# A change to a kernel

A Trainium2 kernel in raw Bass. Each change is traced through the code before it is run; then its result is given, and at the end why.

## The inputs

From the reference program:

~~~python
kernel_name = 'mk_adj_preln_d2_adj_512_bb5bd6'
~~~

The reference program's inputs, by name, type and shape:

~~~text
x: float32 [64, 256, 512]
adj: float32 [64, 256, 256]
L0_gnn_Wq_w: float32 [512, 512]
L0_gnn_Wq_b: float32 [512]
L0_gnn_Wk_w: float32 [512, 512]
L0_gnn_Wk_b: float32 [512]
L0_gnn_Wv_w: float32 [512, 512]
L0_gnn_Wv_b: float32 [512]
L1_gnn_W: float32 [512, 512]
L1_gnn_b: float32 [512]
~~~

## The kernel

This version passes the check below. Parts that the changes do not touch are left out, as marked.

~~~python
import concourse.bass as bass
from concourse import mybir
from contextlib import ExitStack
B, N, D = 64, 256, 512
P = 128
NT = N // P
DC = D // P
HD = D // 2
EPS = 1e-5
def gnn_program(nc, x, adj, wq, bq, wk, bk, wv, bv, w, b, out):
    fp32, f32r = mybir.dt.float32, mybir.dt.float32r
    ALU, ACT, AX = mybir.AluOpType, mybir.ActivationFunctionType, mybir.AxisListType
    ctx = ExitStack()
    with ctx:
        def sb(name, shape, dt=fp32):
            return ctx.enter_context(nc.sbuf_tensor(name, shape, dt))
        def sem(name):
            return ctx.enter_context(nc.semaphore(name))
        def sems(name, n=2):
            return [sem(f"{name}{k}") for k in range(n)]
        m_hi, m_lo = sb("m_hi", [P, DC, D], f32r), sb("m_lo", [P, DC, D], f32r)
        with nc.sbuf_tensor("wt", [P, 7, 2, HD + 2], fp32) as wt:
            pass
        wt_lo, wt_hi = sb("wt_lo", [P, 7, 2, HD + 2], f32r), sb("wt_hi", [P, 7, 2, HD + 2], f32r)
        c_cols = sb("c_cols", [P, 4, 2, 2])
        w_hi, w_lo = sb("w_hi", [P, DC, D], f32r), sb("w_lo", [P, DC, D], f32r)
# ... lines 27 to 35 left out
        adj_in = sb("adj_in", [P, NT, N])
        adj_blocks = sb("adj_blocks", [P, NT, N])
        dn_row = sb("dn_row", [P, N])
# ... lines 39 to 41 left out
        h_dram = nc.dram_tensor("h_scratch", (N, D), fp32, kind="Internal").ap()
        h_blocks, ht = sb("h_blocks", [P, DC, N]), sb("ht", [P, DC, N])
        ht_hi, ht_lo = sb("ht_hi", [P, DC, N], f32r), sb("ht_lo", [P, DC, N], f32r)
# ... lines 45 to 47 left out
        g_hi, g_lo = sb("g_hi", [P, DC, N], f32r), sb("g_lo", [P, DC, N], f32r)
        adjt = sb("adjt", [P, NT, N])
        e = sb("e", [P, NT, N])
        p = sb("p", [P, NT, N])
        p_hi, p_lo = sb("p_hi", [P, NT, N], f32r), sb("p_lo", [P, NT, N], f32r)
        with nc.sbuf_tensor("v", [P, NT, 2, HD + 2], fp32) as v:
            pass
        v_lo, v_hi = sb("v_lo", [P, NT, 2, HD + 2], f32r), sb("v_hi", [P, NT, 2, HD + 2], f32r)
# ... lines 56 to 59 left out
        hat_hi, hat_lo = sb("hat_hi", [P, NT, N], f32r), sb("hat_lo", [P, NT, N], f32r)
        h1_hi, h1_lo = sb("h1_hi", [P, NT, D], f32r), sb("h1_lo", [P, NT, D], f32r)
        z_hi, z_lo = sb("z_hi", [P, DC, N], f32r), sb("z_lo", [P, DC, N], f32r)
# ... lines 63 to 67 left out
        adj_kept, unused_a = sb("adj_kept", [P, NT, N]), sb("unused_a", [P, NT, N])
# ... lines 69 to 79 left out
        ps = ctx.enter_context(nc.psum_tensor("ps", [P, 8, 512], fp32))
        G, Z, O1 = 0, 2, 4
        HT = (2, 4)
        O, O_LAST = (6, 2), (6, 0)
        VA, VB, VC, VD = 4, 5, 6, 7
# ... lines 85 to 88 left out
        B11, T3, B21, B22, T1, T2, T4 = range(7)
        S1, S2, S3, S4 = range(4)
        V1, V2, V3, V4, V5, V6, V7 = range(7)
# ... lines 92 to 99 left out
        w_hi_ready, w_lo_ready = sem("w_hi_ready"), sem("w_lo_ready")
# ... lines 101 to 115 left out
        ht_done, ht_hi_ready, ht_lo_ready = sems("ht_done"), sems("ht_hi_ready"), sems("ht_lo_ready")
        vk_ready = sems("vk_ready")
        g_done, g_hi_ready, g_lo_ready = sems("g_done"), sems("g_hi_ready"), sems("g_lo_ready")
        v_done, v_hi_ready, v_lo_ready = sems("v_done", 7), sems("v_hi_ready", 3), sems("v_lo_ready", 3)
        v_p1_ready, v_p5_ready, v_u2_ready, v_u3_ready = (
            sem("v_p1_ready"), sem("v_p5_ready"), sem("v_u2_ready"), sem("v_u3_ready"))
        v12_ready, v21_ready, v22_ready = sem("v12_ready"), sem("v21_ready"), sem("v22_ready")
        ht_sum_ready, ht_sum_hi_ready, ht_sum_lo_ready = (
            sem("ht_sum_ready"), sem("ht_sum_hi_ready"), sem("ht_sum_lo_ready"))
        s_done, e_ready, p_ready = sems("s_done"), sems("e_ready"), sems("p_ready")
        p_hi_ready, p_lo_ready = sems("p_hi_ready"), sems("p_lo_ready")
        rinv_ready, o_done = sems("rinv_ready"), sems("o_done")
        xb_ready, x1_ready = sem("xb_ready"), sems("x1_ready")
        hat_hi_ready, hat_ready, hat_lo_ready = sem("hat_hi_ready"), sem("hat_ready"), sem("hat_lo_ready")
        h1_ready, h1_lo_ready = sems("h1_ready"), sems("h1_lo_ready")
        z_done, z_hi_ready, z_lo_ready = sems("z_done"), sems("z_hi_ready"), sems("z_lo_ready")
        s_sum_ready, sd_ready, x1b_ready = sem("s_sum_ready"), sem("sd_ready"), sems("x1b_ready")
        o1_done, y_ready = sems("o1_done"), sems("y_ready")
        block = ctx.enter_context(nc.Block())
        def load_blocks(sp, graph):
            rows = graph.rearrange("(i r t q j) -> q r t i j", i=N // 32, r=32, t=NT, q=P // 32, j=32)
            for q in range(P // 32):
                sp.dma_start(adj_blocks[q * 32:(q + 1) * 32].rearrange("r t (i j) -> r t i j", j=32),
                             rows[q]).then_inc(blocks_loaded, 16)
        def load_h_blocks(sp):
            rows = h_dram.rearrange("(g r) (c q j) -> q r c g j", r=32, c=DC, q=P // 32, j=32)
            for q in range(P // 32):
                sp.dma_start(h_blocks[q * 32:(q + 1) * 32].rearrange("r c (g j) -> r c g j", j=32),
                             rows[q]).then_inc(h_blocks_loaded, 16)
        def halves(row):
            return row.rearrange("p (a n) -> p a n", a=2)
        def steps(eng, step):
            step(0, prev=False, main=False, ahead=True)
            step(1, prev=False, main=True, ahead=True)
            step(2, prev=True, main=True, ahead=True, older=False)
            step(3, prev=True, main=True, ahead=True, third=True)
            with eng.Fori(4, B - 1) as this:
                step(this, prev=True, main=True, ahead=True)
            step(B - 1, prev=True, main=True, ahead=True, second=False)
            step(B, prev=True, main=True, ahead=False, second=False)
            step(B + 1, prev=True, main=False, ahead=False, second=False)
        @block.sync
        def _(sp):
# ... lines 159 to 164 left out
            load_blocks(sp, adj.rearrange("g n m -> (g n m)")[0:N * N])
            sp.dma_start(w_in[:], w.rearrange("(c p) d -> p c d", p=P)).then_inc(w_loaded, 16)
            adj_flat, x_flat = adj.rearrange("g n m -> (g n m)"), x.rearrange("g n d -> (g n d)")
            def load_x(this):
                x_second = x_flat[bass.ds(sp.snap((this + 1) * (N * D)), N * D)]
                sp.dma_start(x_in[:], x_second.rearrange("(t p d) -> p t d", p=P, d=D)).then_inc(x_loaded, 16)
            def load_adj(this):
                adj_next = adj_flat[bass.ds(sp.snap(this * (N * N)), N * N)]
                sp.wait_ge(rsum_ready, this)
                sp.dma_start(adj_in[:], adj_next.rearrange("(t p n) -> p t n", p=P, n=N)).then_inc(adj_loaded, 16)
            def load_xb(this):
                x_this = x_flat[bass.ds(sp.snap((this - 1) * (N * D)), N * D)]
# ... lines 177 to 179 left out
            def step(this, prev, main, ahead, older=True, second=True, third=False):
                if prev and not older:
                    load_xb(this)
                if prev and ahead:
# ... lines 184 to 190 left out
                if prev and older:
                    for t in range(NT):
                        sp.wait_ge(y_ready[t], this - 2)
                        sp.dma_start(out[this - 3, t * P:(t + 1) * P, :], y[:, t, :]).then_inc(stored, 16)
                if main and ahead and not third:
                    load_adj(this)
                if prev and ahead:
# ... lines 198 to 218 left out
                if main and ahead:
                    sp.wait_ge(adjt_ready, this)
                    load_blocks(sp, adj_flat[bass.ds(sp.snap(this * (N * N)), N * N)])
# ... lines 222 to 226 left out
            sp.wait_ge(y_ready[0], B)
            sp.dma_start(out[B - 1, 0:P, :], y[:, 0, :]).then_inc(stored, 16)
            for a in range(2):
                sp.wait_ge(y_ready[1], B + a)
                sp.dma_start(out[B - 1, P:2 * P, a * HD:(a + 1) * HD], y[:, 1, a * HD:(a + 1) * HD]).then_inc(stored, 16)
            sp.wait_ge(stored, B * 16 * NT + 16)
        @block.gpsimd
        def _(pool):
# ... lines 235 to 258 left out
            def ht_sums(this):
# ... lines 260 to 263 left out
                pool.tensor_tensor(ht_sum[:, S3], a11, a21, ALU.subtract).then_inc(ht_sum_ready, 1)
                pool.wait_ge(ht_sum_ready, 4 * this - 3)
                pool.tensor_tensor(ht_sum[:, S2], ht_sum[:, S1], a11, ALU.subtract).then_inc(ht_sum_ready, 1)
                pool.wait_ge(ht_sum_ready, 4 * this - 1)
                pool.tensor_tensor(ht_sum[:, S4], a12, ht_sum[:, S2], ALU.subtract).then_inc(ht_sum_ready, 1)
            def ht_sums_low_half(this, k):
                pair = slice(2 * k, 2 * k + 2)
                pool.wait_ge(ht_sum_ready, 4 * this)
                pool.wait_ge(ht_sum_hi_ready, 2 * this - 1 + k)
                pool.tensor_tensor(ht_sum_lo[:, pair], ht_sum[:, pair], ht_sum_hi[:, pair].bitcast(fp32),
                                   ALU.subtract).then_inc(ht_sum_lo_ready, 1)
# ... lines 275 to 277 left out
            def diagonal_ones(graph, behind_ht_low):
                pool.wait_ge(adjt_ready, graph)
                pool.wait_ge(p_ready[1], graph)
                if behind_ht_low:
                    pool.wait_ge(ht_lo_ready[1], graph + 1)
# ... lines 283 to 286 left out
            def hat_low(graph, older):
                pool.wait_ge(hat_hi_ready, graph)
                if older:
                    pool.wait_ge(z_done[1], graph - 1)
                pool.tensor_tensor(hat_lo[:], adjt[:], hat_hi[:].bitcast(fp32), ALU.subtract).then_inc(hat_lo_ready, 1)
            def step(this, prev, main, ahead, older=True, second=True, third=False):
# ... lines 293 to 313 left out
                if main and prev:
# ... lines 315 to 321 left out
                    else:
                        pool.wait_ge(h1_lo_ready[1], this - 1)
                    x_with_bias(this)
                if ahead and not main:
# ... lines 326 to 331 left out
                if main and not prev:
                    x_power(this + 1)
                    pool.wait_ge(w_loaded, 16)
                    pool.tensor_copy(w_hi[:], w_in[:]).then_inc(w_hi_ready, 1)
# ... lines 336 to 339 left out
                if main and ahead:
                    pool.wait_ge(v_done[V3], this)
                    if prev and not older:
                        pool.wait_ge(ht_lo_ready[1], this + 1)
# ... lines 344 to 347 left out
        @block.scalar
        def _(act):
# ... lines 350 to 358 left out
            def m_high():
                for c in range(DC):
                    act.wait_ge(m_done, c + 1)
                    act.activation(m_hi[:, c, :], ps[:, W_BANKS[c], :], ACT.Copy).then_inc(m_hi_ready, 1)
# ... lines 363 to 367 left out
            def wt_high():
                act.wait_ge(c_cols_ready, 1)
                act.activation(wt_hi[:, B11:B21 + 1:2, :, HD:HD + 2], c_cols[:, 0:2], ACT.Copy)
                act.activation(wt_hi[:, T2:T4 + 1, :, HD:HD + 2], c_cols[:, 2:4], ACT.Copy).then_inc(wt_hi_ready, 1)
                for block in (B11, T2, T1, T4, B21, T3, B22):
                    if block == B11:
                        act.wait_ge(wvt_kept[0], 2)
                    elif block in (B21, B22):
                        act.wait_ge(wvt_kept[1], 2)
                    else:
                        act.wait_ge(t_ready, {T1: 1, T2: 2, T3: 3, T4: 4}[block])
                    act.activation(wt_hi[:, block, :, 0:HD], wt[:, block, :, 0:HD], ACT.Copy).then_inc(wt_hi_ready, 1)
            def keep_p1(this):
                act.wait_ge(v_done[V1], this)
                act.activation(v_p1[:], ps[:, VA, 0:HD + 2], ACT.Copy).then_inc(v_p1_ready, 1)
            def keep_p5(this):
                act.wait_ge(v_done[V5], this)
                act.activation(v_p5[:], ps[:, VC, 0:HD], ACT.Copy).then_inc(v_p5_ready, 1)
            def ht_sums_high(this):
                for k in range(2):
                    pair = slice(2 * k, 2 * k + 2)
                    act.wait_ge(ht_sum_ready, 4 * this - 1 + k)
                    act.activation(ht_sum_hi[:, pair], ht_sum[:, pair], ACT.Copy).then_inc(ht_sum_hi_ready, 1)
            def g_high(j, this):
                act.wait_ge(g_done[j], this)
                for m in range(2 * j, 2 * j + 2):
                    last = act.activation(g_hi[:, m, :], ps[:, G + j, m % 2 * N:m % 2 * N + N],
# ... lines 395 to 422 left out
            def z_high(graph):
                for j in range(2):
                    act.wait_ge(z_done[j], graph)
                    act.activation(z_hi[:, 2 * j:2 * j + 2, :].rearrange("p c n -> p (c n)"),
                                   ps[:, Z + j, :], ACT.Copy).then_inc(z_hi_ready[j], 1)
            def hat_high(this):
                act.wait_ge(hat_ready, this)
                act.activation(hat_hi[:], adjt[:], ACT.Copy).then_inc(hat_hi_ready, 1)
            def step(this, prev, main, ahead, older=True, second=True, third=False):
                if main and prev and not older:
                    ht_sums_high(this)
                if main and ahead and prev:
# ... lines 435 to 447 left out
                if prev:
                    if main and not older:
                        keep_p1(this)
                    for t in range(NT):
# ... lines 452 to 454 left out
                        act.activation(h1_hi[:, t, :], x1[:, t, :], ACT.Relu, scale=sc_1[:, t:t + 1],
                                       bias=nb_1[:, t:t + 1]).then_inc(h1_ready[t], 1)
# ... lines 457 to 463 left out
                if main:
# ... lines 465 to 473 left out
                    act.wait_ge(v_done[V2], this)
                    act.activation(v_hi[:, 0, 0, 0:HD], ps[:, VA, 0:HD], ACT.Copy).then_inc(v_hi_ready[0], 1)
# ... lines 476 to 484 left out
                    act.activation(v_hi[:, 0, 1, 0:HD], v[:, 0, 1, 0:HD], ACT.Copy).then_inc(v_hi_ready[1], 1)
                if ahead and not main:
# ... lines 487 to 490 left out
                    for j in range(2):
                        act.wait_ge(ht_ready[j], this + 1)
                        act.activation(ht_hi[:, 2 * j:2 * j + 2, :].rearrange("p c n -> p (c n)"),
                                       ht[:, 2 * j:2 * j + 2, :].rearrange("p c n -> p (c n)"),
                                       ACT.Copy).then_inc(ht_hi_ready[j], 1)
# ... lines 496 to 500 left out
                if prev and older and (ahead or not main):
                    z_high(this - 1)
                if main:
                    act.wait_ge(v21_ready, this)
                    act.wait_ge(v22_ready, this)
                    act.activation(v_hi[:, 1, :, 0:HD], v[:, 1, :, 0:HD], ACT.Copy).then_inc(v_hi_ready[2], 1)
                    if second and prev and older:
                        x_squares(this + 2)
                    for t in range(NT):
                        act.wait_ge(s_done[t], this)
                        act.wait_ge(vk_ready[t], this)
                        act.activation(e[:, t, :], ps[:, G + t, 0:N], ACT.Exp,
                                       bias=vk[:, t:t + 1]).then_inc(e_ready[t], 1)
                    for t in range(NT):
                        act.wait_ge(p_ready[t], this)
                        act.activation(p_hi[:, t, :], p[:, t, :], ACT.Copy).then_inc(p_hi_ready[t], 1)
                if main and not ahead:
                    z_high(this - 1)
                if main and ahead:
                    for j in range(2):
                        act.wait_ge(*((ht_ready[j], this + 1) if prev else (ht_done[j], this + 1)))
                        act.activation(ht_hi[:, 2 * j:2 * j + 2, :].rearrange("p c n -> p (c n)"),
                                       ht[:, 2 * j:2 * j + 2, :].rearrange("p c n -> p (c n)") if prev
                                       else ps[:, HT[1] + j, :],
                                       ACT.Copy).then_inc(ht_hi_ready[j], 1)
                if main and not prev:
                    hat_high(this)
                    act.wait_ge(ht_sum_ready, 4 * this)
                    for j in range(2):
                        act.wait_ge(ht_lo_ready[j], this + 1)
# ... lines 531 to 536 left out
        @block.vector
        def _(dve):
            dve.memset(ones[:], 1.0).then_inc(consts_ready, 1)
            dve.wait_ge(consts_ready, 1)
            dve.tensor_copy(v_hi[:, :, 0, HD:HD + 2], ones[:, 0:2 * NT].rearrange("p (t a) -> p t a", t=NT))
            dve.tensor_scalar(v_lo[:, :, 0, HD:HD + 2], ones[:, 0:2 * NT].rearrange("p (t a) -> p t a", t=NT),
# ... lines 543 to 559 left out
            def m_low():
                for c in range(DC):
                    dve.wait_ge(m_hi_ready, c + 1)
                    dve.tensor_tensor(m_lo[:, c, :], ps[:, W_BANKS[c], :], m_hi[:, c, :].bitcast(fp32),
# ... lines 564 to 575 left out
            def wt_sums():
                def half(block):
                    return wt[:, block, :, 0:HD]
                dve.wait_ge(wvt_kept[0], 2)
                dve.tensor_tensor(half(T1), half(T3), half(B11), ALU.subtract).then_inc(t_ready, 1)
# ... lines 581 to 583 left out
                dve.tensor_tensor(half(T2), half(B22), half(T1), ALU.subtract).then_inc(t_ready, 1)
                dve.tensor_tensor(half(T3), half(B22), half(T3), ALU.subtract).then_inc(t_ready, 1)
                dve.wait_ge(t_ready, 2)
                dve.tensor_tensor(half(T4), half(B21), half(T2), ALU.subtract).then_inc(t_ready, 1)
            def wt_low():
                dve.wait_ge(wt_hi_ready, 1)
                dve.tensor_tensor(wt_lo[:, B11:B21 + 1:2, :, HD:HD + 2], c_cols[:, 0:2],
                                  wt_hi[:, B11:B21 + 1:2, :, HD:HD + 2].bitcast(fp32), ALU.subtract)
                dve.tensor_tensor(wt_lo[:, T2:T4 + 1, :, HD:HD + 2], c_cols[:, 2:4],
                                  wt_hi[:, T2:T4 + 1, :, HD:HD + 2].bitcast(fp32), ALU.subtract).then_inc(wt_lo_ready, 1)
                dve.wait_ge(t_ready, 4)
                for k, block in enumerate((B11, T2, T1, T4, B21, T3, B22)):
                    dve.wait_ge(wt_hi_ready, k + 2)
                    dve.tensor_tensor(wt_lo[:, block, :, 0:HD], wt[:, block, :, 0:HD],
                                      wt_hi[:, block, :, 0:HD].bitcast(fp32), ALU.subtract).then_inc(wt_lo_ready, 1)
            def w_low(part):
                dve.wait_ge(w_hi_ready, 1)
                dve.tensor_tensor(w_lo[:, part], w_in[:, part], w_hi[:, part].bitcast(fp32),
                                  ALU.subtract).then_inc(w_lo_ready, 1)
            def g_low(j, this):
                dve.wait_ge(g_hi_ready[j], this)
                for m in range(2 * j, 2 * j + 2):
                    last = dve.scalar_tensor_tensor(
                        g_lo[:, m, :], ps[:, G + j, m % 2 * N:m % 2 * N + N], u_col[:, m:m + 1],
                        g_hi[:, m, :].bitcast(fp32), ALU.add, ALU.subtract)
                last.then_inc(g_lo_ready[j], 1)
            def value_u2(this):
                dve.wait_ge(v_done[V6], this)
                dve.wait_ge(v_p1_ready, this)
                dve.tensor_tensor(v_u2[:], ps[:, VB, 0:HD + 2], v_p1[:], ALU.add).then_inc(v_u2_ready, 1)
            def value_u3(this):
                dve.wait_ge(v_done[V7], this)
                dve.tensor_tensor(v_u3[:], ps[:, VB, 0:HD + 2], v_p1[:], ALU.add).then_inc(v_u3_ready, 1)
            def value_sums(this):
                dve.wait_ge(v_done[V4], this)
                dve.wait_ge(v_u3_ready, this)
                dve.tensor_tensor(v[:, 1, 0, 0:HD], ps[:, VD, 0:HD], v_u3[:, 0:HD], ALU.add).then_inc(v21_ready, 1)
                dve.scalar_tensor_tensor(vk[:, 1:2], ps[:, VD, HD:HD + 1], bb_col[:, 0:1], v_u3[:, HD:HD + 1],
                                         ALU.add, ALU.add).then_inc(vk_ready[1], 1)
                dve.wait_ge(v_done[V3], this)
# ... lines 624 to 627 left out
            def value_low(this):
                dve.wait_ge(v_hi_ready[0], this)
                dve.tensor_tensor(v_lo[:, 0, 0, 0:HD], ps[:, VA, 0:HD], v_hi[:, 0, 0, 0:HD].bitcast(fp32),
                                  ALU.subtract).then_inc(v_lo_ready[0], 1)
                dve.tensor_scalar(vk[:, 0:1], ps[:, VA, HD:HD + 1], bb_col[:, 0:1], None,
                                  ALU.add).then_inc(vk_ready[0], 1)
            def value_low_upper(this):
                dve.wait_ge(v_hi_ready[1], this)
                dve.tensor_tensor(v_lo[:, 0, 1, 0:HD], v[:, 0, 1, 0:HD], v_hi[:, 0, 1, 0:HD].bitcast(fp32),
                                  ALU.subtract).then_inc(v_lo_ready[1], 1)
            def value_low_lower(this):
                dve.wait_ge(v_hi_ready[2], this)
                dve.tensor_tensor(v_lo[:, 1, :, 0:HD], v[:, 1, :, 0:HD], v_hi[:, 1, :, 0:HD].bitcast(fp32),
                                  ALU.subtract).then_inc(v_lo_ready[2], 1)
# ... lines 642 to 651 left out
            def transpose_h(this):
                dve.wait_ge(h_blocks_loaded, (this - 1) * (16 * P // 32))
                dve.wait_ge(ht_sum_ready, 4 * this)
                for j in range(2):
                    dve.wait_ge(ht_hi_ready[j], this)
                    dve.wait_ge(ht_lo_ready[j], this)
                    dve.transpose(ht[:, 2 * j:2 * j + 2, :].rearrange("p c n -> p (c n)"),
                                  h_blocks[:, 2 * j:2 * j + 2, :].rearrange("p c n -> p (c n)")).then_inc(ht_ready[j], 1)
            def transpose_adjacency(this, prev):
                dve.wait_ge(blocks_loaded, this * (16 * P // 32))
                if prev:
                    dve.wait_ge(hat_lo_ready, this - 1)
# ... lines 664 to 671 left out
            def z_low(graph):
                for j in range(2):
                    dve.wait_ge(z_hi_ready[j], graph)
                    dve.tensor_tensor(z_lo[:, 2 * j:2 * j + 2, :].rearrange("p c n -> p (c n)"),
                                      ps[:, Z + j, :],
                                      z_hi[:, 2 * j:2 * j + 2, :].rearrange("p c n -> p (c n)").bitcast(fp32),
# ... lines 678 to 681 left out
            def h1_low(t, graph):
                dve.wait_ge(h1_ready[t], graph)
                dve.tensor_tensor(h1_lo[:, t, :], h1[:, t, :], h1_hi[:, t, :].bitcast(fp32),
                                  ALU.subtract).then_inc(h1_lo_ready[t], 1)
            def ht_low(graph, bank):
                for j in range(2):
                    dve.wait_ge(ht_hi_ready[j], graph)
                    dve.tensor_tensor(ht_lo[:, 2 * j:2 * j + 2, :].rearrange("p c n -> p (c n)"),
                                      ht[:, 2 * j:2 * j + 2, :].rearrange("p c n -> p (c n)") if bank is None
                                      else ps[:, bank + j, :],
                                      ht_hi[:, 2 * j:2 * j + 2, :].rearrange("p c n -> p (c n)").bitcast(fp32),
                                      ALU.subtract).then_inc(ht_lo_ready[j], 1)
            def result(t, graph, scale):
                dve.wait_ge(o1_done[t], graph)
                dve.wait_ge(x1b_ready[t], graph)
                dve.scalar_tensor_tensor(y[:, t, :], ps[:, O1 + t, :], scale[:, t:t + 1], x1b[:, t, :],
                                         ALU.mult, ALU.add).then_inc(y_ready[t], 1)
# ... lines 699 to 709 left out
            def keep_x1(t, graph, banks=O):
                bank = banks[t]
                dve.wait_ge(o_done[t], graph)
                dve.reciprocal(rinv[:, t:t + 1], ps[:, bank, HD:HD + 1]).then_inc(rinv_ready[t], 1)
                dve.wait_ge(rinv_ready[t], graph)
                dve.scalar_tensor_tensor(halves(x1[:, t, :]), ps[:, bank:bank + 2, 0:HD], rinv[:, t:t + 1],
# ... lines 716 to 731 left out
            def p_low(this):
                for t in range(NT):
                    dve.wait_ge(p_hi_ready[t], this)
                    dve.tensor_tensor(p_lo[:, t, :], p[:, t, :], p_hi[:, t, :].bitcast(fp32),
                                      ALU.subtract).then_inc(p_lo_ready[t], 1)
            def step(this, prev, main, ahead, older=True, second=True, third=False):
                if prev and not main:
                    dve.wait_ge(xb_ready, this - 1)
                    dve.wait_ge(dn_ready, this - 1)
                    keep_x1(0, this - 1, O_LAST)
                    last_variance(0, this - 1)
                    keep_x1(1, this - 1, O_LAST)
# ... lines 744 to 751 left out
                    dve.wait_ge(y_ready[0], this - 2)
                    dve.wait_ge(y_ready[1], this - 2)
                if prev and main:
# ... lines 755 to 762 left out
                    if older:
                        dve.wait_ge(y_ready[1], this - 2)
# ... lines 765 to 785 left out
                    if not older:
                        value_u2(this)
                        w_low(slice(0, 2))
# ... lines 789 to 808 left out
                if prev and not older:
# ... lines 810 to 812 left out
                    w_low(slice(2, DC))
                if prev and ahead and older:
# ... lines 815 to 817 left out
                if ahead and not main:
                    x_mean(this + 1)
                    x_variance(this + 1)
                    x_shift(this + 1)
                    for c in range(2):
                        dve.wait_ge(wvt_done, c + 1)
                        dve.tensor_copy(wt[:, B11:B11 + 2, c, 0:HD], halves(ps[:, WV_BANKS[c], :])).then_inc(wvt_kept[0], 1)
                    for j in range(2):
                        dve.wait_ge(ht_done[j], this + 1)
                        dve.tensor_copy(ht[:, 2 * j:2 * j + 2, :].rearrange("p c n -> p (c n)"),
                                        ps[:, HT[0] + j, :]).then_inc(ht_ready[j], 1)
                    transpose_adjacency(this + 1, False)
                    turn_dn(this + 1, False)
                if main:
                    if not prev:
                        x_shift(this + 1)
                    value_u3(this)
                    value_sums(this)
                    if not prev or older:
                        value_low(this)
                    if second and prev and older:
                        x_mean(this + 2)
                if prev and older and (ahead or not main):
                    z_low(this - 1)
                if prev and not main:
                    sums_of_l(this - 1, True)
                    dve.wait_ge(sd_ready, this - 1)
                    add_bias(0, this - 1)
                    add_bias(1, this - 1)
                if main:
                    value_low_upper(this)
                    value_low_lower(this)
                    if second and prev:
                        x_variance(this + 2)
                    dve.wait_ge(adjt_ready, this)
                    for t in range(NT):
                        dve.wait_ge(e_ready[t], this)
                        dve.tensor_tensor(p[:, t, :], e[:, t, :], adjt[:, t, :], ALU.mult).then_inc(p_ready[t], 1)
                    if second and prev and older:
                        x_shift(this + 2)
                    p_low(this)
                    if prev and not older:
                        transpose_h(this)
                        ht_low(this + 1, None)
                if main and not ahead:
                    z_low(this - 1)
                if main and not prev:
                    ht_low(this + 1, HT[1])
                if main and ahead and (not prev or older):
                    sums_of_l(this, prev)
                if main and ahead and prev and older:
                    ht_low(this + 1, None)
                if main and prev and not older:
                    x_shift(this + 2)
                    dve.wait_ge(xb_ready, this)
                    for t in range(NT):
                        keep_x1(t, this)
                        last = x1_stats(t, this)
                    last.then_inc(bn_1_done, 1)
                if ahead and not main:
                    ht_low(this + 1, HT[0])
                    m_low()
                    wt_sums()
                    x_mean(this + 2)
                    wt_low()
                if main and not prev:
                    x_mean(this + 2)
                if prev and main and ahead:
                    if older:
                        dve.wait_ge(stored, (this - 2) * (16 * NT))
                    result(0, this - 1, d)
                    result(1, this - 1, d)
                if prev and not main:
                    dve.wait_ge(stored, (this - 2) * (16 * NT))
                    result(0, this - 1, dn)
                    for a in range(2):
                        cols = slice(a * HD, (a + 1) * HD)
                        dve.wait_ge(o1_done[1], this - 1 + a)
                        dve.wait_ge(x1b_ready[1], this - 1)
                        dve.scalar_tensor_tensor(y[:, 1, cols], ps[:, O1 + 1 + a, cols], dn[:, 1:2], x1b[:, 1, cols],
                                                 ALU.mult, ALU.add).then_inc(y_ready[1], 1)
# ... lines 899 to 913 stand in the diff
                    pe.matmul(ps[:, WARM_BANK, 0:P], ones[:], ones[:], start=True, stop=True)
            def m_product(parts):
                for o in parts:
                    pe.wait_ge(wqk_loaded[o], 32)
                    for c in range(DC):
                        last = pe.matmul(ps[:, W_BANKS[c], :], wk_in[:, o, c * P:(c + 1) * P], wq_in[:, o, :],
                                         start=(o == 0), stop=(o == DC - 1))
                        if o == DC - 1:
                            last.then_inc(m_done, 1)
            def transpose_wv(parts):
                for c in parts:
                    for o in range(DC):
                        last = pe.transpose(ps[:, WV_BANKS[c], o * P:(o + 1) * P], wv_in[:, o, c * P:(c + 1) * P],
                                            ident[:])
                    last.then_inc(wvt_done, 1)
            def transpose_ht(this, bank):
                pe.wait_ge(h_ready[0], this)
                pe.wait_ge(h_ready[1], this)
                for c in range(DC):
                    for t in range(NT):
                        last = pe.transpose(ps[:, bank + c // 2, c % 2 * N + t * P:c % 2 * N + (t + 1) * P],
                                            h[:, t, c * P:(c + 1) * P], ident[:])
                    if c % 2:
                        last.then_inc(ht_done[c // 2], 1)
            def bias_products():
                pe.wait_ge(parts_ready, DC)
                pe.wait_ge(bb_part_ready, 1)
                for m in range(DC):
                    pe.matmul(ps[:, U_BANK, m:m + 1], u_part[:, m * P:(m + 1) * P], ones[:, 0:1],
                              start=True, stop=True)
                pe.matmul(ps[:, U_BANK, DC:DC + 1], ones[:], bb_part[:], start=True, stop=True)
                for m in range(DC):
# ... lines 946 to 954 stand in the diff
                def sums(k):
                    return ht_sum_hi[:, k], ht_sum_lo[:, k]
                def weights_ready(k):
                    if not prev:
                        pe.wait_ge(wt_lo_ready, k)
                upper, lower, whole = slice(0, P), slice(P, 2 * P), slice(0, P)
                if prev and older:
                    pe.wait_ge(y_ready[0], this - 2)
                    pe.wait_ge(y_ready[1], this - 2)
                if prev and not older:
                    pe.wait_ge(ht_ready[0], this)
# ... lines 966 to 974 stand in the diff
                value(V5, VC, sums(S1), whole, T1, HD)
                weights_ready(5)
                value(V4, VD, ht_rows(1), lower, T4, HD + 2)
                pe.wait_ge(v_p1_ready, this)
# ... lines 979 to 1054 stand in the diff
                if main and prev and ahead:
                    neighbours(this)
                if main:
                    scores(this)
                if main and not ahead:
                    neighbours(this)
                if ahead and not main:
                    warm_up()
                    m_product(range(DC - 1))
                    pe.wait_ge(ident_ready, 1)
                    pe.wait_ge(wv_loaded, 16)
                    transpose_wv(range(2))
                    transpose_ht(this + 1, HT[0])
                    m_product(range(DC - 1, DC))
                    pe.wait_ge(wvt_kept[0], 2)
                    bias_products()
                    pe.wait_ge(ht_lo_ready[0], this + 1)
                    pe.wait_ge(ht_lo_ready[1], this + 1)
                    transpose_wv(range(2, DC))
                    pe.wait_ge(m_lo_ready, DC)
                if main and ahead and not prev:
                    pe.wait_ge(v_lo_ready[0], this)
                    pe.wait_ge(vk_ready[0], this)
                    pe.wait_ge(v_u3_ready, this)
                    transpose_ht(this + 1, HT[1])
                    for k in range(15):
                        pe.matmul(ps[:, Z, 0:N], m_hi[:, 0, 0:P], m_hi[:, 0, 0:N], start=True, stop=True)
                if main and prev and ahead:
# ... lines 1083 to 1101 stand in the diff
                    first_result(1, this, older)
                if prev and not main:
                    last_graph(this - 1)
            steps(pe, step)
_INS = ["x", "adj", "L0_gnn_Wq_w", "L0_gnn_Wq_b", "L0_gnn_Wk_w", "L0_gnn_Wk_b", "L0_gnn_Wv_w", "L0_gnn_Wv_b",
        "L1_gnn_W", "L1_gnn_b"]
def kernel(**inputs):
    import numpy as _np
    import concourse.bacc as _bacc
    from concourse import mybir as _mybir
    from concourse.bass_utils import run_bass_kernel_spmd as _run
    nc = _bacc.Bacc("TRN2", target_bir_lowering=False, num_devices=1)
    arrays, args = {}, []
    for name in _INS:
        a = _np.ascontiguousarray(inputs[name])
        arrays[f"in_{name}_dram"] = a
        args.append(nc.dram_tensor(f"in_{name}_dram", a.shape, _mybir.dt.from_np(a.dtype), kind="ExternalInput").ap())
    out = nc.dram_tensor("out_dram", (B, N, D), _mybir.dt.float32, kind="ExternalOutput").ap()
    gnn_program(nc, *args, out)
    r = _run(nc, [arrays], core_ids=[0])
    return r.results[0]["out_dram"]
~~~

## The check

Each version is built for the chip and then run in the instruction-level simulator with its race detector on. The run must end, and the outputs must be finite and agree with the reference within bounds. A version can fail by a data race, a semaphore race, a deadlock, NaN or inf, wrong values, a read of memory that it has not written, or a refusal by the build. The simulator fills memory that was never written with NaN and refuses most reads of bytes that still belong to an earlier tile.

## Change 1, to the kernel above

~~~diff
--- before.py
+++ after.py
@@ -899,15 +899,11 @@
             steps(dve, step)
         @block.tensor
         def _(pe):
-            def product(dst, chunks, a, cols, b, first=True):
-                (a_hi, a_lo), (b_hi, b_lo) = a, b
+            def term(dst, chunks, a, cols, b, start=False, stop=False, check=True):
                 for c in range(chunks):
-                    pe.matmul(dst, a_hi[:, c, cols], b_hi[:, c, :], start=(first and c == 0), stop=False,
-                              skip_group_check=not first)
-                    pe.matmul(dst, a_hi[:, c, cols], b_lo[:, c, :], start=False, stop=False, skip_group_check=not first)
-                    end = pe.matmul(dst, a_lo[:, c, cols], b_hi[:, c, :], start=False, stop=(c == chunks - 1),
-                                    skip_group_check=not first)
-                return end
+                    last = pe.matmul(dst, a[:, c, cols], b[:, c, :], start=(start and c == 0),
+                                     stop=(stop and c == chunks - 1), skip_group_check=not check)
+                return last
             def warm_up():
                 pe.wait_ge(consts_ready, 1)
                 for k in range(9):
@@ -946,9 +942,14 @@
                     last = pe.matmul(ps[:, U_BANK, DC + 1 + m:DC + 2 + m], c_part[:, m * P:(m + 1) * P], ones[:, 0:1],
                                      start=True, stop=True)
                 last.then_inc(u_done, 1)
-            def value(k, bank, left, cols, block, width, first=True):
-                product(ps[:, bank, 0:width], 2, left, cols,
-                        (wt_hi[:, block, :, 0:width], wt_lo[:, block, :, 0:width]), first).then_inc(v_done[k], 1)
+            def value(k, bank, left, cols, block, width, first=True, sums_low=None):
+                dst, (left_hi, left_lo) = ps[:, bank, 0:width], left
+                right_hi, right_lo = wt_hi[:, block, :, 0:width], wt_lo[:, block, :, 0:width]
+                term(dst, 2, left_hi, cols, right_hi, start=first, check=first)
+                term(dst, 2, left_hi, cols, right_lo, check=first)
+                if sums_low is not None:
+                    pe.wait_ge(ht_sum_lo_ready, sums_low)
+                term(dst, 2, left_lo, cols, right_hi, stop=True, check=first).then_inc(v_done[k], 1)
             def values(this, prev, older):
                 def ht_rows(i):
                     return ht_hi[:, 2 * i:2 * i + 2, :], ht_lo[:, 2 * i:2 * i + 2, :]
@@ -966,9 +967,9 @@
                     pe.wait_ge(ht_ready[1], this)
                 weights_ready(2)
                 value(V1, VA, ht_rows(0), upper, B11, HD + 2)
-                pe.wait_ge(ht_sum_lo_ready, 2 * this - 1)
+                pe.wait_ge(ht_sum_hi_ready, 2 * this - 1)
                 weights_ready(3)
-                value(V6, VB, sums(S2), whole, T2, HD + 2)
+                value(V6, VB, sums(S2), whole, T2, HD + 2, sums_low=2 * this - 1)
                 if prev:
                     pe.wait_ge(x1_ready[0], this - 1)
                 weights_ready(4)
@@ -979,76 +980,96 @@
                 weights_ready(6)
                 value(V2, VA, ht_rows(1), upper, B21, HD + 2, first=False)
                 pe.wait_ge(v_u2_ready, this)
-                pe.wait_ge(ht_sum_lo_ready, 2 * this)
+                pe.wait_ge(ht_sum_hi_ready, 2 * this)
                 weights_ready(7)
-                value(V7, VB, sums(S3), whole, T3, HD, first=False)
+                value(V7, VB, sums(S3), whole, T3, HD, first=False, sums_low=2 * this)
                 pe.wait_ge(v_p5_ready, this)
                 weights_ready(8)
                 value(V3, VC, sums(S4), whole, B22, HD, first=False)
             def first_result(t, this, older):
+                dst, rows = ps[:, O1 + t, :], slice(t * P, (t + 1) * P)
+                if t == 0:
+                    pe.wait_ge(z_hi_ready[0], this - 1)
+                    pe.wait_ge(z_hi_ready[1], this - 1)
+                pe.wait_ge(*((vk_ready[0], this) if t == 0 else (v_u3_ready, this)))
+                term(dst, DC, z_hi, rows, w_hi, start=True)
+                if not older and t == 0:
+                    pe.wait_ge(w_lo_ready, 2)
+                term(dst, DC, z_hi, rows, w_lo)
                 if t == 0:
                     pe.wait_ge(z_lo_ready[0], this - 1)
                     pe.wait_ge(z_lo_ready[1], this - 1)
-                pe.wait_ge(*((vk_ready[0], this) if t == 0 else (v_u3_ready, this)))
-                if not older and t == 0:
-                    for j in range(2):
-                        pair = slice(2 * j, 2 * j + 2)
-                        pe.wait_ge(w_lo_ready, 1 + j)
-                        last = product(ps[:, O1 + t, :], 2, (z_hi[:, pair], z_lo[:, pair]), slice(0, P),
-                                       (w_hi[:, pair], w_lo[:, pair]), first=(j == 0))
-                else:
-                    last = product(ps[:, O1 + t, :], DC, (z_hi, z_lo), slice(t * P, (t + 1) * P), (w_hi, w_lo))
+                last = term(dst, DC, z_lo, rows, w_hi, stop=True)
                 last.then_inc(o1_done[t], 1)
             def neighbours(this):
-                pe.wait_ge(hat_lo_ready, this - 1)
-                pe.wait_ge(h1_lo_ready[1], this - 1)
+                pe.wait_ge(hat_hi_ready, this - 1)
+                pe.wait_ge(h1_ready[0], this - 1)
+                pe.wait_ge(h1_ready[1], this - 1)
                 for m in range(DC):
-                    cols = slice(m * P, (m + 1) * P)
-                    last = product(ps[:, Z + m // 2, m % 2 * N:m % 2 * N + N], NT,
-                                   (h1_hi, h1_lo), cols, (hat_hi, hat_lo))
+                    dst, cols = ps[:, Z + m // 2, m % 2 * N:m % 2 * N + N], slice(m * P, (m + 1) * P)
+                    term(dst, NT, h1_hi, cols, hat_hi, start=True)
+                    if m == 0:
+                        pe.wait_ge(hat_lo_ready, this - 1)
+                    term(dst, NT, h1_hi, cols, hat_lo)
+                    if m == 0:
+                        pe.wait_ge(h1_lo_ready[0], this - 1)
+                        pe.wait_ge(h1_lo_ready[1], this - 1)
+                    last = term(dst, NT, h1_lo, cols, hat_hi, stop=True)
                     if m % 2:
                         last.then_inc(z_done[m // 2], 1)
             def scores(this):
                 pe.wait_ge(g_lo_ready[1], this)
                 for t in range(NT):
-                    cols = slice(t * P, (t + 1) * P)
-                    product(ps[:, G + t, 0:N], DC,
-                            (g_hi, g_lo), cols, (ht_hi, ht_lo)).then_inc(s_done[t], 1)
+                    dst, cols = ps[:, G + t, 0:N], slice(t * P, (t + 1) * P)
+                    term(dst, DC, g_hi, cols, ht_hi, start=True)
+                    term(dst, DC, g_hi, cols, ht_lo)
+                    term(dst, DC, g_lo, cols, ht_hi, stop=True).then_inc(s_done[t], 1)
             def last_graph(graph):
-                pe.wait_ge(hat_lo_ready, graph)
+                def z_term(c, m, left, right, start=False, stop=False):
+                    return pe.matmul(ps[:, Z + m // 2, m % 2 * N:m % 2 * N + N], left[:, c, m * P:(m + 1) * P],
+                                     right[:, c, :], start=start, stop=stop, skip_group_check=True)
+                pe.wait_ge(hat_hi_ready, graph)
+                for c in range(NT):
+                    pe.wait_ge(h1_ready[c], graph)
+                    for m in range(DC):
+                        z_term(c, m, h1_hi, hat_hi, start=(c == 0 and m % 2 == 0))
+                    pe.wait_ge(hat_lo_ready, graph)
+                    for m in range(DC):
+                        z_term(c, m, h1_hi, hat_lo)
                 for c in range(NT):
                     pe.wait_ge(h1_lo_ready[c], graph)
                     for m in range(DC):
-                        cols = slice(m * P, (m + 1) * P)
-                        dst = ps[:, Z + m // 2, m % 2 * N:m % 2 * N + N]
-                        pe.matmul(dst, h1_hi[:, c, cols], hat_hi[:, c, :], start=(c == 0 and m % 2 == 0), stop=False,
-                                  skip_group_check=True)
-                        pe.matmul(dst, h1_hi[:, c, cols], hat_lo[:, c, :], start=False, stop=False,
-                                  skip_group_check=True)
-                        last = pe.matmul(dst, h1_lo[:, c, cols], hat_hi[:, c, :], start=False, stop=(c == NT - 1),
-                                         skip_group_check=True)
+                        last = z_term(c, m, h1_lo, hat_hi, stop=(c == NT - 1))
                         if c == NT - 1 and m % 2:
                             last.then_inc(z_done[m // 2], 1)
                 for t in range(NT):
+                    rows = slice(t * P, (t + 1) * P)
                     for a in range(1 + t):
                         cols = slice(a * HD, (a + 1) * HD) if t else slice(0, D)
+                        dst = ps[:, O1 + t + a, cols]
+                        pe.wait_ge(y_ready[t], graph - 1)
+                        for j in range(2):
+                            pair = slice(2 * j, 2 * j + 2)
+                            pe.wait_ge(z_hi_ready[j], graph)
+                            term(dst, 2, z_hi[:, pair], rows, w_hi[:, pair, cols], start=(j == 0))
+                            term(dst, 2, z_hi[:, pair], rows, w_lo[:, pair, cols])
                         for j in range(2):
                             pair = slice(2 * j, 2 * j + 2)
                             pe.wait_ge(z_lo_ready[j], graph)
-                            if j == 0:
-                                pe.wait_ge(y_ready[t], graph - 1)
-                            last = product(ps[:, O1 + t + a, cols], 2, (z_hi[:, pair], z_lo[:, pair]),
-                                           slice(t * P, (t + 1) * P), (w_hi[:, pair, cols], w_lo[:, pair, cols]),
-                                           first=(j == 0))
+                            last = term(dst, 2, z_lo[:, pair], rows, w_hi[:, pair, cols], stop=(j == 1))
                         last.then_inc(o1_done[t], 1)
             def step(this, prev, main, ahead, older=True, second=True, third=False):
                 if main:
-                    pe.wait_ge(ht_lo_ready[0], this)
-                    pe.wait_ge(ht_lo_ready[1], this)
+                    pe.wait_ge(ht_hi_ready[0], this)
+                    pe.wait_ge(ht_hi_ready[1], this)
                     for m in range(DC):
-                        cols = slice(m * P, (m + 1) * P)
-                        last = product(ps[:, G + m // 2, m % 2 * N:m % 2 * N + N], DC,
-                                       (m_hi, m_lo), cols, (ht_hi, ht_lo))
+                        dst, cols = ps[:, G + m // 2, m % 2 * N:m % 2 * N + N], slice(m * P, (m + 1) * P)
+                        term(dst, DC, m_hi, cols, ht_hi, start=True)
+                        term(dst, DC, m_lo, cols, ht_hi)
+                        if m == 0:
+                            pe.wait_ge(ht_lo_ready[0], this)
+                            pe.wait_ge(ht_lo_ready[1], this)
+                        last = term(dst, DC, m_hi, cols, ht_lo, stop=True)
                         if m % 2:
                             last.then_inc(g_done[m // 2], 1)
                     values(this, prev, older)
@@ -1083,19 +1104,29 @@
                     first_result(0, this, older)
                     first_result(1, this, older)
                 if main:
-                    pe.wait_ge(p_lo_ready[1], this)
+                    pe.wait_ge(p_hi_ready[0], this)
                     if not prev:
                         pe.wait_ge(consts_ready, 2)
-                    for part in v_lo_ready:
+                    for part in v_hi_ready:
                         pe.wait_ge(part, this)
                     pe.wait_ge(v12_ready, this)
                     pe.wait_ge(v21_ready, this)
                     pe.wait_ge(vk_ready[1], this)
                     for t in range(NT):
                         cols = slice(t * P, (t + 1) * P)
-                        for a, width in enumerate((HD + 2, HD)):
-                            last = product(ps[:, (O if ahead else O_LAST)[t] + a, 0:width], NT, (p_hi, p_lo), cols,
-                                           (v_hi[:, :, a, 0:width], v_lo[:, :, a, 0:width]))
+                        halves_of_o = [(ps[:, (O if ahead else O_LAST)[t] + a, 0:width], v_hi[:, :, a, 0:width],
+                                        v_lo[:, :, a, 0:width]) for a, width in enumerate((HD + 2, HD))]
+                        pe.wait_ge(p_hi_ready[t], this)
+                        for dst, right_hi, right_lo in halves_of_o:
+                            term(dst, NT, p_hi, cols, right_hi, start=True)
+                        if t == 0:
+                            for part in v_lo_ready:
+                                pe.wait_ge(part, this)
+                        for dst, right_hi, right_lo in halves_of_o:
+                            term(dst, NT, p_hi, cols, right_lo)
+                        pe.wait_ge(p_lo_ready[t], this)
+                        for dst, right_hi, right_lo in halves_of_o:
+                            last = term(dst, NT, p_lo, cols, right_hi, stop=True)
                         last.then_inc(o_done[t], 1)
                 if main and not ahead:
                     first_result(0, this, older)
~~~

### Trace

1. The hunks, in the diff's order.
   - `product` is replaced by `term`, one of the three hi/lo sweeps over the chunks.
   - `value` becomes three sweeps, with an optional late wait on `ht_sum_lo_ready`. It touches banks 4 to 7.
   - `values` waits on `ht_sum_hi_ready` (2*this-1, 2*this) ahead of V6 and V7.
   - `first_result` waits on `z_hi_ready` first and `z_lo_ready` before the last sweep. Banks 4, 5.
   - `neighbours` waits on `hat_hi_ready` and `h1_ready`, then on the low parts inside m == 0. Banks 2, 3.
   - `scores` only reorders its sweeps. Banks 0, 1.
   - `last_graph` gets `z_term` and splits both products.
   - `step` waits on `ht_hi_ready` before the g product and on `ht_lo_ready` inside m == 0.
   - The o product waits on `p_hi_ready[0]`, all of `v_hi_ready`, then per t on `p_hi_ready[t]`, `v_lo_ready` and `p_lo_ready[t]`. Banks 6, 7 and 2, 3, or 6, 7 and 0, 1.

2. Is each group still well formed in `term`? With chunks = 2, the first sweep has start at c = 0 only, the second neither flag, and the third stops at c = 1. In `neighbours`, m = 1 starts a group in the bank of m = 0, but m = 0 has finished all its sweeps by then. In the o loop the two open groups sit in banks 6 and 7, so neither start clears the other's written-bits. In `z_term`, start falls on c == 0 and m % 2 == 0. m = 1 finds its bits clear and overwrites, as the Trainium skill's PSUM page describes for a shared bank. The grouping holds.

3. g product, this = 1, 2, middle, 64. `m_hi` and `m_lo` are read with `ht_hi` after `ht_hi_ready[0]` and `[1]`; `ht_lo` is first read after both low waits. Were the low waits also guarding banks? From this = 2, banks 0 and 1 were last read by ACT's Exp for graph this-1. That comes before ACT's `p_hi` copies, whose semaphores PE takes in the earlier step. At this = 2, HT[1] = 4 means DVE's `ht_low` reads banks 4 and 5. V1 writes bank 4 only after the m == 0 waits on `ht_lo_ready`. This part stays ordered.

4. `values`. ACT increments `ht_sum_hi_ready` twice per graph: 2*this-1 covers S1 and S2, 2*this covers S3 and S4. V6 uses S2: its hi sweeps follow 2*this-1 and its low sweep follows `sums_low` = 2*this-1. V5 then reads S1, pair 0, both halves covered. V7 uses S3 with 2*this for both. V3 uses S4, covered by the same values. V7 still follows `v_u2_ready`, so bank 5 has been read. Counts match.

5. `neighbours`. `h1_hi[:, 0]` and `[:, 1]` are both read by every sweep, and both `h1_ready[0]` and `h1_ready[1]` are waited on. `hat_lo` and `h1_lo` each have their wait before first use. Banks 2 and 3 held O[1] of graph this-1. DVE's `keep_x1` read them before `x1` existed, and `h1_ready` follows `x1`. Closed by `act.activation(h1_hi[:, t, :], x1[:, t, :], ...)`.

6. `first_result`. `z_hi` halves both waited; `z_lo` waited before the third sweep at t = 0, and t = 1 follows in PE order. At this = 2, `w_hi` is read before `w_lo_ready`. An ordering could come through `vk_ready[0]`, whose DVE increment at this = 2 is in lines left out. `w_low(slice(0, 2))`, which waits on `w_hi_ready`, is printed early in DVE's step. This is not settled by the printed lines, so no finding is taken from it.

7. `last_graph`. At c = 0 only `h1_hi[:, 0]` and `hat_hi`, `hat_lo` are read, and `h1_ready[0]` covers the first. At c = 1 `h1_ready[1]` is waited on. Here `z_term` takes one c, so waiting per c matches the data. The final product waits on `z_hi_ready[j]` and `z_lo_ready[j]` for the pair j it reads, and on `y_ready[t]` before touching the bank. All consistent.

8. The o product, t = 0. The waits before the first matmul are `p_hi_ready[0]`, `v_hi_ready[0..2]`, `v12_ready`, `v21_ready`, `vk_ready[1]`, then `p_hi_ready[0]` again. The call is `term(dst, NT, p_hi, cols, right_hi, start=True)` with NT = 2 and cols = 0:128. `term` reads `a[:, c, cols]` for c = 0 and 1: `p_hi[:, 0, 0:128]` and `p_hi[:, 1, 0:128]`. Who writes the second?

9. ACT writes it: `act.activation(p_hi[:, t, :], p[:, t, :], ACT.Copy).then_inc(p_hi_ready[t], 1)`. For t = 0 the increment is on `p_hi_ready[0]` and covers only `p_hi[:, 0, :]`, all 256 columns. The t = 1 slab comes afterwards, behind `act.wait_ge(p_ready[1], this)`, and signals `p_hi_ready[1]`. So the first index of `p_hi` is the key block (the contraction chunk), while t in PE's loop is the query block, picked by cols. The index in the wait does not match the slab read. The removed `p_lo_ready[1]` wait had covered both slabs of both tensors.

10. Could another wait order `p_hi[:, 1, :]` before the read? `v_hi_ready[2]` is incremented by ACT before its Exp loop, hence earlier than any `p_hi` write. `v12_ready`, `v21_ready` and `vk_ready[1]` belong to the value sums, before p. `first_result` waits on z, `vk_ready[0]` and `v_u3_ready`, and at this = 2 on `w_lo_ready`, none behind p. Nothing on PE before this read reaches `p_hi_ready[1]`.

11. The low sweep repeats it. At t = 0, `pe.wait_ge(p_lo_ready[0], this)` precedes reads of `p_lo[:, 0, 0:128]` and `p_lo[:, 1, 0:128]`. DVE writes slab 1 after its own wait on `p_hi_ready[1]`, and signals `p_lo_ready[1]`. PE takes that semaphore only at t = 1. So there are two unordered pairs, on every graph from this = 1 to 64.

12. What would this look like at this = 1? PE's c = 1 matmul starts one matmul after `p_hi_ready[0]`, about when ACT is still copying slab 1. Depending on timing, bytes could be unwritten (NaN) at graph 1 or stale later. The missing ordering exists on every schedule; the unwritten read depends on timing.

13. Weighing. Groups, banks and the remaining waits hold as far as printed. The slab-1 reads of `p_hi` and `p_lo` at t = 0 have no wait behind their writers. A race report between ACT's write and PE's read of `p_hi[:, 1, 0:128]` in the first graph is the expected first failure, with a read of unwritten memory as the timing-dependent alternative.

Verdict before the run: it fails with a data race (chance of passing: 3 in 100).

### Result

The version failed with a data race.

~~~text
RaceCondition: Single-core race (core 0)
READ(p_hi) without proper synchronization with prior op WRITE(p_hi) which is Activation instruction #54, but this READ is only synchronized with Activation instructions through #53.
Prior Instruction I-641 : ACT Activation wait:S[p_ready1]>=1 out=[dt.float32r@p_hi_set+256:[[512, 128], [1, 256]]] in=[dt.float32@p_set+256:[[512, 128], [1, 256]], 0, 1, 0] func=ActivationFunctionType.Copy  update:S[p_hi_ready1]++1
Current Instruction I-1990 :  PE Matmult out=[dt.float32@ps_set+3072:[[4096, 128], [1, 258]]] in=[dt.float32r@v_hi_set+516:[[1032, 128], [1, 258]], dt.float32r@p_hi_set+256:[[512, 128], [1, 128]]] start_tensor_calc=False stop_tensor_calc=False tile_size=(128, 128) tile_position=(0, 0) 
~~~

## Trying a fix

Steps 8 to 10 found this: Activation #54 is the `p_hi[:, 1, :]` copy signalling `p_hi_ready1`; PE's I-1990 reads it at offset 256, synchronized only through #53. Step 11's `p_lo` pair has the same slip. At t = 0, both sweeps need the slab-1 semaphore.

~~~diff
--- before.py
+++ after.py
@@ -1105,5 +1105,5 @@
                     first_result(1, this, older)
                 if main:
-                    pe.wait_ge(p_hi_ready[0], this)
+                    pe.wait_ge(p_hi_ready[1], this)
                     if not prev:
                         pe.wait_ge(consts_ready, 2)
@@ -1125,5 +1125,5 @@
                         for dst, right_hi, right_lo in halves_of_o:
                             term(dst, NT, p_hi, cols, right_lo)
-                        pe.wait_ge(p_lo_ready[t], this)
+                        pe.wait_ge(p_lo_ready[1], this)
                         for dst, right_hi, right_lo in halves_of_o:
                             last = term(dst, NT, p_lo, cols, right_hi, stop=True)
~~~

The head wait covers `p_hi` slab 1, and the loop's wait at t = 0 still names slab 0. `p_lo_ready[1]` follows both DVE subtractions, as in the passing version. Both semaphores reach `this` without PE's o product, so no deadlock is added, and no count changes. The risk is a second fault hidden by the first, above all around `w_hi` at this = 2 or in the last graph, where lines are left out. Chance of passing: 80 in 100.

The patched version passed the check.

The run confirms that the two edits together pass; the version was not run on a chip. It cures the `p_hi` race. No run tested the `p_lo` edit alone, though the code supports it. The cause's "both sweeps need the slab-1 semaphore" is false: three sweeps read those slabs at t = 0, two of `p_hi` and one of `p_lo`. The first c = 0 matmul gives up its overlap with the slab-1 copy; ordering by c, as `last_graph` does, could keep it.

## Why change 1 failed

A product that contracts over both key slabs reads both of them within its first output block, so each matmul must be ordered behind the write of the slab that it reads. At t = 0 nothing ordered the c = 1 matmuls behind the writes of slab 1. This follows from the loop over c in `term`; the Trainium skill's architecture page says that engines synchronise only through semaphores. Before the change, `pe.wait_ge(p_lo_ready[1], this)` protected every slab of both tensors. A chip could read stale or unwritten `p_hi` bytes (not run).

The trace in hindsight. Steps 8 to 10 decided it, by asking who writes `p_hi[:, 1, 0:128]` and finding `p_hi_ready[1]`.

Step 2 is false in "In the o loop the two open groups sit in banks 6 and 7": that is t = 0; at t = 1 they are 2 and 3, or 0 and 1 in the last graph. Step 8's list "The waits before the first matmul are" omits `pe.wait_ge(consts_ready, 2)` at this = 1. Step 5 is false in "are both read by every sweep": the third sweep, `term(dst, NT, h1_lo, cols, hat_hi, stop=True)`, reads `h1_lo` and not `h1_hi`. Step 1 lists `v_lo_ready` among the waits "per t", but that wait stands under `if t == 0:`. Step 10's "none behind p" is false at this = 64: there `z_high(this - 1)` and `z_low(this - 1)` stand after the `p_hi` copies and after `p_low(this)`. PE calls `first_result` after the o product in that step, so these waits cannot order the read. None of these changes the finding.

Step 6 rested on left-out lines; the patched version keeps those lines and passes, which settles the `w_hi` doubt for the simulator only. Step 12's timing was a guess. The second unordered pair, `p_lo` slab 1 (step 11), was reported by no run; the patched version orders it.

To carry over. When one late wait is split into waits per index, check whether the index of each semaphore is the one the matmul contracts over or the one it slices by; a product that contracts over all slabs reads every slab within its first output block, so each slab's semaphore, or one that follows it, must be waited on before the first matmul that reads that slab.
